# Two graph layers: softmax attention, then degree-scaled edge message sums

A Trainium2 kernel in raw Bass, and a series of changes to it. Each change is traced through the code, then its result is given.

The kernel runs two graph layers over 500 tiles of 100 nodes, taken as 50 batches of ten tiles, and reads a window of 128 edges for each tile. In each layer the vector engine makes statistics, membership masks and sums, the scalar engine applies the normalising relu and copies PSUM banks out, and the tensor engine transposes, projects and aggregates. Buffers are split by batch parity or by pair parity, and the eight PSUM banks are shared by name among several uses. Counted semaphores order the engines: in the batches most waiters compute their threshold from the batch number, the raises per batch and the position inside the batch. `steps` unrolls the first and last batches around a hardware loop of two batches, and `long_tiles` handles the tiles in its list chunk by chunk after each layer's batches.

## The inputs

The reference program's inputs, by name, type and shape:

~~~text
x: float32 [50000, 128]
src: int32 [50000]
dst: int32 [50000]
edge_attr_64: float32 [50000, 64]
L0_gnn_Wq: float32 [128, 128]
L0_gnn_bq: float32 [128]
L0_gnn_Wk: float32 [128, 128]
L0_gnn_bk: float32 [128]
L0_gnn_Wv: float32 [128, 128]
L0_gnn_bv: float32 [128]
L0_gnn_Wskip: float32 [128, 128]
L0_gnn_bskip: float32 [128]
L1_gnn_W_kernel: float32 [128, 256]
L1_gnn_W_bias: float32 [256]
L1_gnn_We_kernel: float32 [64, 128]
L1_gnn_We_bias: float32 [128]
~~~

## The kernel

This version passes the check below. Parts that the changes do not touch are left out, as marked.

~~~python
from contextlib import ExitStack
import numpy as np
import concourse.bass as bass
from concourse import mybir
from concourse.alu_op_type import AluOpType as ALU
F32 = mybir.dt.float32
BF16 = mybir.dt.bfloat16
I32 = mybir.dt.int32
ACT = mybir.ActivationFunctionType
AX_X = mybir.AxisListType.X
N, D, E, HEADS, DE = 50000, 128, 50000, 4, 64
CH = D // HEADS
NODES = 100
TILES = N // NODES
WIN = 128
B = 10
BATCHES = TILES // B
PAIRS = B // 2
BH = B * HEADS
FIRST = PAIRS - 1
EPS = 1e-5
BIG = 3.0e38
SCALE = 1.0 / float(np.sqrt(CH))
ROWS = 125
EROWS = E // ROWS
TG = TILES // ROWS
RSQRT_BITS = float(0x5F3759DF)
NEWTON = 3
N_IDX, N_SEG, N_STAT, N_TILE, N_MID, N_FIN = 4, 3, 4 + 3 * NEWTON, 3 * PAIRS, 4, 4 * PAIRS
N_OUT = 3 * PAIRS
def fin_count(j, n):
    return n + 1 if j == 0 else 4 + 8 * ((j - 1) // 2) + 2 * n + (j - 1) % 2 + 1
STAT_STEPS = N_STAT + 1
T_DVE = (STAT_STEPS + 8, STAT_STEPS + 6)
T_ACT = (3, 2)
T_PE = (2, 2)
C_DVE = (STAT_STEPS + 16, STAT_STEPS + 4)
C_ACT = (4, 2)
C_PE = (5, 2)
NEVER = 2.0 * TILES
class Batch:
    def __init__(self, off, i=None):
        self.off, self.i = off, i
    def plus(self, n):
        return Batch(self.off + n, self.i)
    @property
    def par(self):
        return self.off % 2
    @property
    def known(self):
        return self.i is None
    def count(self, per, n):
        return self.off * per + n if self.known else self.i * (2 * per) + (self.off * per + n)
    def half(self, per, n):
        return (self.off // 2) * per + n if self.known else self.i * per + ((self.off // 2) * per + n)
def wait(eng, sem, value):
    if isinstance(value, int) and value <= 0:
        return
    eng.wait_ge(sem, value)
def pairs_ahead(k, j):
    return k.plus(j // PAIRS), j % PAIRS
def exists(k):
    return not k.known or 0 <= k.off < BATCHES
def steps(eng, body, first, last):
    inner = first + 3
    rounds = (last - 4 - inner) // 2
    for n in range(first, inner):
        body(Batch(n))
    with eng.Fori(0, rounds) as i:
        for n in (inner, inner + 1):
            body(Batch(n, i))
    for n in range(inner + 2 * rounds, last + 1):
        body(Batch(n))
def build(nc, x, edges, ea, Wq, bq, Wk, bk, Wv, bv, Ws, bs, W1, b1, We, be, out):
    x1 = nc.dram_tensor("x1_rows", (N, D), F32, kind="Internal").ap()
    starts_dram = nc.dram_tensor("window_starts", (2 * TG, ROWS), I32, kind="Internal").ap()
    with ExitStack() as ctx:
        def sb(name, shape, dt=F32):
            return ctx.enter_context(nc.sbuf_tensor("sb_" + name, shape, dt))
        def bank(name):
            return ctx.enter_context(nc.psum_tensor("ps_" + name, [128, 512], F32))
        def sem(name):
            return ctx.enter_context(nc.semaphore(name))
# ... lines 84 to 177 left out
        att = sb("att", [NODES, 2, 2, D])
        xo = sb("xo", [NODES, 2, B, D])
        eaw = sb("eaw", [128, 2, B, 128])
        aggT = sb("aggT", [128, 2, 3, NODES])
        yself = att[:, 0]
        deg = sb("deg", [NODES, 2, 1])
        banks = [bank(f"b{n}") for n in range(8)]
        ps_hT, ps_qkv = banks[0:2], banks[2:4]
        ps_dv, ps_misc, ps_agg, ps_mT = banks[4], banks[5], banks[6], banks[7]
        ps_pair = [ps_agg, ps_mT]
        ps_t1, ps_self, ps_msg = banks[0:2], banks[2:4], [banks[4], banks[6]]
        const_load = sem("const_load")
        const_made = sem("const_made")
        bias_step = sem("bias_step")
        bias_placed = sem("bias_placed")
        search = sem("search")
        heads_load = sem("heads_load")
        heads_spread = sem("heads_spread")
        rows_gather = sem("rows_gather")
# ... lines 197 to 206 left out
                def s(name):
                    return sem(f"L{n}_{name}")
# ... lines 209 to 241 left out
                def s(name):
                    return sem(f"L{n}_long_{name}")
# ... lines 244 to 263 left out
        def long_tiles(eng, L, S, before, chunk, after):
            for p in range(2):
                eng.wait_ge(L.stored[p], 16 * (BATCHES // 2))
            eng.wait_ge(list_step, 12)
            count = eng.value_load(long_count[0:1, 0:1], min_val=0, max_val=TILES)
            cursor = eng.alloc_register(f"L{S.n}_cursor_{eng.engine.name}")
            chunks = eng.alloc_register(f"L{S.n}_chunks_{eng.engine.name}")
            eng.reg_mov(cursor, 0)
            eng.reg_mov(chunks, 1)
            for primed, by in S.first[eng.engine.name]:
                eng.sem_inc(primed, by)
            with eng.If(count > 0):
                with eng.Fori(1, count + 1) as i:
                    tile = eng.value_load(next_long[0:1, bass.ds(eng.snap(cursor), 1)], min_val=0, max_val=TILES - 1)
                    first = eng.value_load(first_chunk[0:1, bass.ds(tile, 1)], min_val=0, max_val=EROWS - 1)
                    end = eng.value_load(end_chunk[0:1, bass.ds(tile, 1)], min_val=1, max_val=EROWS)
                    if before:
                        before(i, tile, eng.snap(chunks))
                    with eng.Fori(first, end) as c:
                        if chunk:
                            chunk(c, tile, eng.snap(chunks))
                        eng.reg_add(chunks, chunks, 1)
                    if after:
                        after(i, tile, eng.snap(chunks))
                    eng.reg_mov(cursor, tile + 1)
        @block.sync
        def _(sp):
# ... lines 291 to 300 left out
            with nc.allow_non_contiguous_dma(reason="400 words, once"):
                sp.dma_start(heads_i[:], edges.rearrange("(r c) two -> r c two", c=ROWS)[:, 0, 1:2]
                             .rearrange("r o -> o r")).then_inc(heads_load, 16)
            sp.dma_start(all_e[:], edges.rearrange("(r c) two -> r (c two)", c=EROWS)).then_inc(all_edges_load, 16)
            sp.wait_ge(list_step, 1)
            with nc.allow_non_contiguous_dma(reason="a word a partition, once"):
                sp.dma_start(next_e[0:ROWS - 1, :], edges.rearrange("(r c) two -> r c two", c=EROWS)[1:ROWS, 0, 1:2]
                             ).then_inc(all_edges_load, 16)
            sp.wait_ge(search, 9)
            sp.dma_start(starts_dram, st_i[:]).then_inc(starts_out, 16)
            sp.wait_ge(starts_out, 16)
            sp.dma_start(starts[0:1, 0:2 * TILES], starts_dram.rearrange("(o g) r -> o (g r)", o=1)
                         ).then_inc(starts_in, 16)
            sp.wait_ge(bias_step, 7)
            sp.dma_start(bsplit[0:3, :], bpart[0:1, :, :]).then_inc(bias_placed, 16)
            sp.dma_start(weaug[DE:DE + 1, :], bmsg[:]).then_inc(bias_placed, 16)
            sp.wait_ge(starts_in, 16)
            def batch_starts(k):
                _, found = nc.values_load_multi_w_load_instructions(
                    starts[0:1, bass.ds(k.count(B, 0), B)], engines=(sp.engine,), min_val=0, max_val=E - WIN,
                    skip_runtime_bounds_check_because="counts of edges, held to E - WIN where they were made")
                return found
            def windows(k):
                p = k.par
                wait(sp, L0.idx, k.plus(-2).count(N_IDX, 2))
                sp.wait_ge(starts_in, 16)
                for t, start in enumerate(batch_starts(k)):
                    sp.dma_start(rows_i[t:t + 1, p, :],
                                 edges[bass.ds(start, WIN), :].rearrange("(o e) two -> o (e two)", o=1)
                                 ).then_inc(L0.win[p], 16)
            def features(k):
                p = k.par
                wait(sp, L1.agg, k.plus(-2).count(B, B))
                sp.wait_ge(starts_in, 16)
                for t, start in enumerate(batch_starts(k)):
                    sp.dma_start(eaw[:, p, t, 0:DE], ea[bass.ds(start, WIN), :]).then_inc(L1.ea[p], 16)
            def nodes(L, k, table, part):
                p = k.par
                first, last = ((0, 2 * FIRST), (2 * FIRST, B))[part]
                wait(sp, L.tile, k.plus(-2).count(N_TILE, 3 * last // 2))
                rows = table[bass.ds(k.count(B * NODES, first * NODES), (last - first) * NODES), :]
                sp.dma_start(xn[:, p, first:last, :], rows.rearrange("(t n) d -> n t d", n=NODES)
                             ).then_inc(L.xn[part][p], 16)
            def store(L, k, table, done_sem, per):
                p = k.par
                sp.wait_ge(done_sem, k.count(per, per))
                rows = table[bass.ds(k.count(B * NODES, 0), B * NODES), :]
                sp.dma_start(rows.rearrange("(t n) d -> n t d", n=NODES), xo[:, p, :, :]).then_inc(L.stored[p], 16)
            def step(L, table, to, done, per, k):
                if exists(k.plus(1)):
                    nodes(L, k.plus(1), table, 1)
# ... lines 352 to 367 left out
            def long_rows(L, S, table):
                def before(i, tile, n):
                    sp.wait_ge(S.dve_tile, i * T_DVE[S.n])
                    sp.sem_inc(S.go, 1)
                    sp.dma_start(xn[:, 0, 0, :], table[bass.ds(tile * NODES, NODES), :]).then_inc(S.rows, 16)
                return before
            def long_edges(S):
                def chunk(c, tile, n):
                    sp.wait_ge(S.dve, n * C_DVE[S.n])
                    sp.sem_inc(S.go, 1)
                    sp.dma_start(chunk_e[:], edges[bass.ds(c * ROWS, ROWS), :]).then_inc(S.edges, 16)
                    if S is S1:
                        sp.dma_start(eaw[0:ROWS, 0, 0, 0:DE], ea[bass.ds(c * ROWS, ROWS), :]).then_inc(S.feat, 16)
                return chunk
            def long_store(S, to):
                def after(i, tile, n):
                    sp.wait_ge(S.dve_tile, i * T_DVE[S.n] + T_DVE[S.n])
                    sp.sem_inc(S.go, 1)
                    sp.dma_start(to[bass.ds(tile * NODES, NODES), :], xo[:, 0, 0, :]).then_inc(S.stored, 16)
                    sp.wait_ge(S.stored, i * 16)
                    sp.sem_inc(S.go, 1)
                return after
# ... lines 390 to 450 left out
        def _(dve):
# ... lines 452 to 511 left out
            def list_long_tiles():
# ... lines 513 to 518 left out
                dve.wait_ge(falls_summed, 1)
                dve.tensor_scalar(unsorted[:, 0:1], ps_mT[0:1, 0:1], 1.0, None, ALU.min).then_inc(list_step, 1)
                dve.wait_ge(list_step, 4)
                dve.tensor_scalar(unsorted[:, 1:2], unsorted[:, 0:1], -1.0, 1.0, ALU.mult, ALU.add)
# ... lines 523 to 539 left out
            def idx_rows(k):
                p = k.par
                dve.wait_ge(L0.win[p], k.half(16 * B, 16 * B))
                wait(dve, L0.turned_idx, k.plus(-2).count(1, 1))
                wait(dve, L0.spread, k.plus(-2).count(1, 1))
                pairs = rows_i[:, p, :].rearrange("b (e two) -> b e two", two=2)
                dve.tensor_copy(rows_f[:, p, 0, :], pairs[:, :, 0]).then_inc(L0.idx, 1)
                dve.tensor_scalar(rows_f[:, p, 1, :], pairs[:, :, 1], n0tab[:, bass.ds(k.count(1, 0), 1)], None,
                                  ALU.subtract).then_inc(L0.idx, 1)
            def idx_cols(k):
                dve.wait_ge(L0.turned_idx, k.count(1, 1))
                cols = bass.ds(k.count(B, 0), B)
                dve.tensor_copy(src_all[:, cols], ps_misc[:, 0:B]).then_inc(L0.idx, 1)
                dve.tensor_copy(drel_all[:, cols], ps_misc[:, B:2 * B]).then_inc(L0.idx, 1)
            def gather_cols(L, k):
                dve.wait_ge(L0.idx, k.count(N_IDX, 3))
                wait(dve, L.gat[k.par], k.half(16 * B, 0))
                dve.tensor_scalar(src_idx[:, k.par, :], src_all[:, bass.ds(k.count(B, 0), B)], 0, None, ALU.add
                                  ).then_inc(L.cols, 1)
            def segment_mask(k):
                p = k.par
                dve.wait_ge(L0.spread, k.count(1, 1))
                wait(dve, L0.seg, k.plus(-1).count(N_SEG, N_SEG))
                dve.tensor_copy(drep[:], ps_misc[0:BH, 0:WIN]).then_inc(L0.seg, 1)
                dve.wait_ge(L0.seg, k.count(N_SEG, 1))
                dve.tensor_tensor(dne[:], drep[:, 1:WIN], drep[:, 0:WIN - 1], ALU.not_equal).then_inc(L0.seg, 1)
                dve.wait_ge(L0.seg, k.count(N_SEG, 2))
                dve.tensor_scalar(segm[:, p, 1:WIN], dne[:], -BIG, None, ALU.mult).then_inc(L0.seg, 1)
            def members(L, k, first, last, used):
                p, tiles = k.par, last - first
                dve.wait_ge(L0.idx, k.count(N_IDX, 4))
                wait(dve, L.agg, used)
                dve.tensor_tensor(member[:, p, first:last, :],
                                  drel_all[:, bass.ds(k.count(B, first), tiles)].unsqueeze(2)
                                  .to_broadcast([128, tiles, NODES]),
                                  iota[:].unsqueeze(1).to_broadcast([128, tiles, NODES]), ALU.is_equal
                                  ).then_inc(L.member, 1)
            def source_stats(L, k):
                p = k.par
                dve.wait_ge(L.gat[p], k.half(16 * B, 16 * B))
                wait(dve, L.stat, k.plus(-2).count(N_STAT, 1))
                for t in range(B):
                    ins = dve.bn_stats(st[:, p, B + t, :], xs[:, p, t, :])
                ins.then_inc(L.bn, 1)
            def node_stats(L, k, part):
                p = k.par
                first, last = ((0, 2 * FIRST), (2 * FIRST, B))[part]
                dve.wait_ge(L.xn[part][p], k.half(16, 16))
                if part == 0:
                    wait(dve, L.stat, k.plus(-2).count(N_STAT, 1))
                for t in range(first, last):
                    ins = dve.bn_stats(st[0:NODES, p, t, :], xn[:, p, t, :])
                if part == 1:
                    ins.then_inc(L.bn, 1)
            def stat_math(n, p, c):
                if n == 0:
# ... lines 596 to 617 left out
            def stat_step(L, k, n):
                if n == 0:
                    dve.wait_ge(L.bn, k.count(2, 2))
                    wait(dve, L.shift, k.plus(-1).count(1, 1))
                else:
                    dve.wait_ge(L.stat, k.count(N_STAT, n))
                if n == N_STAT - 1:
                    wait(dve, L.relu, k.plus(-2).count(2 * B, 2 * B))
                stat_math(n, k.par, slice(0, 2 * B)).then_inc(L.shift if n == N_STAT else L.stat, 1)
            def all_stats(L, k):
                source_stats(L, k)
                node_stats(L, k, 0)
                node_stats(L, k, 1)
                for n in range(N_STAT + 1):
                    stat_step(L, k, n)
# ... lines 633 to 641 left out
            def below_max(k):
                p = k.par
                dve.wait_ge(L0.maxT, k.count(1, 1))
                wait(dve, L0.exp, k.plus(-1).count(1, 1))
                dve.tensor_tensor(dl[:], alpha[:, p, 0:BH], ps_misc[:, 0:BH], ALU.subtract).then_inc(L0.mid, 1)
            def weigh(k):
                p = k.par
# ... lines 649 to 704 left out
                def stats(*numbers):
                    for n in numbers:
                        if nxt:
                            stat_step(L0, k.plus(1), n)
# ... lines 709 to 763 left out
            def sum_step(k, j, n):
                p, q = k.par, (k.par * PAIRS + j) % 2
                t2 = slice(2 * j, 2 * j + 2)
                a = ps_self[q][0:NODES, 0:2 * D].rearrange("n (t c) -> n t c", t=2)
                m = ps_msg[q][0:NODES, 0:2 * (D + 4)].rearrange("n (t c) -> n t c", t=2)
                if n == 0:
                    dve.wait_ge(L1.qkv, k.count(B, 2 * j + 2))
                    wait(dve, L1.tile, k.count(N_OUT, 3 * j))
                    dve.tensor_tensor(yself[:], xn[:, p, t2, :], a, ALU.add).then_inc(L1.tile, 1)
                elif n == 1:
                    dve.tensor_scalar(deg[:], m[:, :, D:D + 1], 1.0, None, ALU.max).then_inc(L1.tile, 1)
                else:
                    dve.wait_ge(L1.tile, k.count(N_OUT, 3 * j + 2))
                    if j == 0:
                        wait(dve, L1.stored[p], k.half(16, 0))
                    for t in range(2):
                        ins = dve.scalar_tensor_tensor(xo[:, p, 2 * j + t, :], m[:, t, 0:D], deg[:, t, :],
                                                       yself[:, t, :], ALU.mult, ALU.add)
                    ins.then_inc(L1.tile, 1)
            def step1(k):
                nxt, nxt2 = (exists(k.plus(n)) for n in (1, 2))
                def sums(j, first):
                    for n in range(3):
                        sum_step(k, j, n)
                        if nxt and first is not None:
                            stat_step(L1, k.plus(1), first + n)
                if nxt2:
                    gather_cols(L1, k.plus(2))
                if nxt:
                    node_stats(L1, k.plus(1), 0)
                sums(0, None)
                if nxt:
                    node_stats(L1, k.plus(1), 1)
                    stat_step(L1, k.plus(1), 0)
                sums(1, 1)
                if nxt:
                    for n in range(4, 9):
                        stat_step(L1, k.plus(1), n)
                    for n in range(9, STAT_STEPS):
                        stat_step(L1, k.plus(1), n)
                sums(2, None)
                if nxt:
                    members(L1, k.plus(1), 0, B, k.plus(-1).count(B, B))
                sums(3, None)
                sums(4, None)
                if nxt2:
                    source_stats(L1, k.plus(2))
            def long_node_stats(S):
                def before(i, tile, n):
                    base = i * T_DVE[S.n]
                    dve.wait_ge(S.rows, i * 16)
                    dve.bn_stats(st[0:NODES, 0, 0, :], xn[:, 0, 0, :]).then_inc(S.dve_tile, 1)
                    for m in range(STAT_STEPS):
                        dve.wait_ge(S.dve_tile, base + (1 + m))
                        stat_math(m, 0, slice(0, 1)).then_inc(S.dve_tile, 1)
                    dve.memset(acc[:], 0.0).then_inc(S.dve_tile, 1)
                    dve.memset(run_max[:], -BIG).then_inc(S.dve_tile, 1)
                    dve.wait_ge(S.pe_tile, i * T_PE[S.n] + 2)
                    if S is S0:
                        ins = dve.tensor_tensor(xsk[:, 0, 0, :], xn[:, 0, 0, :], ps_dv[0:NODES, 0:D], ALU.add)
                    else:
                        ins = dve.tensor_tensor(yself[:, 0, :], xn[:, 0, 0, :], ps_self[0][0:NODES, 0:D], ALU.add)
                    ins.then_inc(S.dve_tile, 1)
                return before
            def long_members(S, tile, n):
                base = n * C_DVE[S.n]
                dve.wait_ge(S.edges, n * 16)
                dve.tensor_scalar(chunk_d[:], chunk_e[:, 1:2], n0all[0:ROWS, bass.ds(tile, 1)], None, ALU.subtract
                                  ).then_inc(S.dve, 1)
                dve.wait_ge(S.dve, base + 1)
                dve.tensor_scalar(member[0:ROWS, 0, 0, :], iota[0:ROWS, :], chunk_d[:], None, ALU.is_equal
                                  ).then_inc(S.dve, 1)
            def long_source_stats(S, n, first):
                base = n * C_DVE[S.n] + first
                dve.wait_ge(S.gathered, n * 16)
# ... lines 839 to 842 left out
            def long_chunk0(c, tile, n):
# ... lines 844 to 855 left out
                for h in range(HEADS):
                    ins = dve.scalar_tensor_tensor(masked[:, h, :], member[0:ROWS, 0, 0, :], alpha[0:ROWS, 0, h:h + 1],
                                                   outside[:], ALU.mult, ALU.add)
                ins.then_inc(S.dve, 1)
                dve.wait_ge(S.pe, n * C_PE[0] + 3)
                dve.tensor_reduce(chunk_max[:], ps_agg[0:NODES, 0:HEADS * ROWS].rearrange("n (h e) -> n h e", h=HEADS),
# ... lines 862 to 883 left out
                dve.wait_ge(S.pe, n * C_PE[0] + 5)
                dve.tensor_tensor(acc[:], acc[:], ps_agg[0:NODES, 0:D + HEADS], ALU.add).then_inc(S.dve, 1)
            def long_finish0(i, tile, n):
                S, base = S0, i * T_DVE[0] + (STAT_STEPS + 4)
# ... lines 888 to 898 left out
            def long_chunk1(c, tile, n):
                long_members(S1, tile, n)
                long_source_stats(S1, n, 2)
                dve.wait_ge(S1.pe, n * C_PE[1] + 2)
                dve.tensor_tensor(acc[:], acc[:], ps_msg[0][0:NODES, 0:D + HEADS], ALU.add).then_inc(S1.dve, 1)
# ... lines 904 to 906 left out
                dve.wait_ge(S1.dve_tile, i * T_DVE[1] + (STAT_STEPS + 5))
                dve.scalar_tensor_tensor(xo[:, 0, 0, :], acc[:, 0:D], deg[:, 0, :], yself[:, 0, :],
                                         ALU.mult, ALU.add).then_inc(S1.dve_tile, 1)
            long_tiles(dve, L0, S0, long_node_stats(S0), long_chunk0, long_finish0)
            dve.wait_ge(long_done[0], 1)
            for n in range(2):
                gather_cols(L1, Batch(n))
            members(L1, Batch(0), 0, B, 0)
            all_stats(L1, Batch(0))
            source_stats(L1, Batch(1))
            steps(dve, step1, 0, BATCHES - 1)
            long_tiles(dve, L1, S1, long_node_stats(S1), long_chunk1, long_finish1)
        @block.scalar
        def _(act):
            def relu_tile(L, k, j, t, freed_sem, freed):
                p, q, n = k.par, (k.par * PAIRS + j) % 2, 2 * j + t
                if n == 0:
                    act.wait_ge(L.shift, k.count(1, 1))
                wait(act, freed_sem, freed)
                nc.scalar.activation(hn[:, q, t, :], xn[:, p, n, :], ACT.Relu,
                                     scale=rstd[0:NODES, p, n:n + 1], bias=shift[0:NODES, p, n:n + 1]
                                     ).then_inc(L.relu, 1)
                nc.scalar.activation(hs[:, q, t, :], xs[:, p, n, :], ACT.Relu,
                                     scale=rstd[:, p, B + n:B + n + 1], bias=shift[:, p, B + n:B + n + 1]
                                     ).then_inc(L.relu, 1)
            def relu_pair(L, k, j, freed_sem, freed):
                for t in range(2):
                    relu_tile(L, k, j, t, freed_sem, freed)
            def copy_hT(k, j):
                q = (k.par * PAIRS + j) % 2
                act.wait_ge(L0.hT, k.count(PAIRS, j + 1))
                wait(act, L0.dv, k.plus(-1).count(PAIRS, j + 1))
                src = ps_hT[q][:, :].rearrange("c (t s n) -> c t s n", t=2, s=2)
                nc.scalar.copy(hT[:, j, :, 0, 0:NODES], src[:, :, 0, 0:NODES])
                nc.scalar.copy(hT[:, j, :, 1, :], src[:, :, 1, :]).then_inc(L0.hT_sb, 1)
            def copy_qkv(k, j):
                p = k.par
                for t in range(2 * j, 2 * j + 2):
                    act.wait_ge(L0.qkv, k.count(B, t + 1))
                    if t == 0:
                        wait(act, L0.mid, k.plus(-2).count(N_MID, 4))
                    nc.scalar.copy(qkv[:, p, t, :], ps_qkv[t % 2][:, 0:3 * D]).then_inc(L0.qkv_sb, 1)
            def copy_memberT(k, g):
                t, n = 4 * g, min(4, B - 4 * g)
                act.wait_ge(L0.mT, k.count(3, g + 1))
                if g == 0:
                    wait(act, L0.dv, k.plus(-2).count(PAIRS, PAIRS))
                nc.scalar.copy(memberT[:, k.par, t:t + n, :],
                               ps_mT[0:NODES, 0:n * WIN].rearrange("n (t e) -> n t e", e=WIN)).then_inc(L0.mT_sb, 1)
            def exps(k):
                p = k.par
                act.wait_ge(L0.mid, k.count(N_MID, 3))
                wait(act, L0.agg, k.plus(-2).count(PAIRS, PAIRS))
                nc.scalar.activation(vw[:, p, :, D:D + HEADS], dl[:].rearrange("e (t h) -> e t h", h=HEADS),
                                     ACT.Exp, scale=SCALE).then_inc(L0.exp, 1)
            def step0(k):
                this, prev = exists(k), exists(k.plus(-1))
                for j in range(PAIRS):
                    ahead, a = pairs_ahead(k, j + 1)
                    if exists(ahead) and (this or a >= 1):
                        copy_hT(ahead, a)
                    if this and j == 0:
                        copy_memberT(k, 0)
                    ahead, a = pairs_ahead(k, j + 2)
                    if exists(ahead) and (this or a >= 2):
                        relu_pair(L0, ahead, a, L0.hT, ahead.count(PAIRS, a - 1))
                    if this and j == 0:
                        copy_memberT(k, 1)
                    if prev and j == 1:
                        exps(k.plus(-1))
                    if this:
                        copy_qkv(k, j)
                    if this and j == 0:
                        copy_memberT(k, 2)
            act.wait_ge(zeroed, 11)
            relu_pair(L0, Batch(0), 0, L0.hT, 0)
            copy_hT(Batch(0), 0)
            relu_pair(L0, Batch(0), 1, L0.hT, 0)
            steps(act, step0, 0, BATCHES)
            def copy_agg(k, t):
                act.wait_ge(L1.agg, k.count(B, t + 1))
                wait(act, L1.qkv, k.count(B, t - 1))
                nc.scalar.copy(aggT[:, t % 2, :, :],
                               ps_t1[t % 2][:, 0:3 * NODES].rearrange("c (s n) -> c s n", s=3)
                               ).then_inc(L1.hT_sb, 1)
            def step1(k):
                for j in range(PAIRS):
                    for t in range(2):
                        ahead, a = pairs_ahead(k, j + 2)
                        if exists(ahead):
                            relu_tile(L1, ahead, a, t, L1.agg, ahead.count(B, 2 * a - 3 + t))
                        ahead, a = pairs_ahead(k, j + 1)
                        if exists(ahead):
                            copy_agg(ahead, 2 * a + t)
            def long_turned_rows(S):
                def before(i, tile, n):
                    act.wait_ge(S.dve_tile, i * T_DVE[S.n] + (1 + STAT_STEPS))
                    nc.scalar.activation(hn[:, 0, 0, :], xn[:, 0, 0, :], ACT.Relu, scale=rstd[0:NODES, 0, 0:1],
                                         bias=shift[0:NODES, 0, 0:1]).then_inc(S.act_tile, 1)
                    act.wait_ge(S.pe_tile, i * T_PE[S.n] + 1)
                    nc.scalar.copy(hT[:, 0, 0, 0, 0:NODES], ps_hT[0][:, 0:NODES]).then_inc(S.act_tile, 1)
                    if S is S0:
                        act.wait_ge(S.pe_tile, i * T_PE[0] + 2)
                        nc.scalar.copy(qkv[0:NODES, 0, 0, 0:D], ps_qkv[0][0:NODES, 0:D]).then_inc(S.act_tile, 1)
                return before
            def long_relu(S, n):
                act.wait_ge(S.dve, n * C_DVE[S.n] + (STAT_STEPS + 4 - S.n))
                nc.scalar.activation(hs[0:ROWS, 0, 0, :], xs[0:ROWS, 0, 0, :], ACT.Relu, scale=rstd[0:ROWS, 0, 1:2],
                                     bias=shift[0:ROWS, 0, 1:2]).then_inc(S.act, 1)
            def long_chunk0(c, tile, n):
                long_relu(S0, n)
                act.wait_ge(S0.pe, n * C_PE[0] + 1)
                nc.scalar.copy(hT[:, 0, 0, 1, 0:ROWS], ps_hT[0][:, 0:ROWS])
                nc.scalar.copy(memberT[:, 0, 0, 0:ROWS], ps_mT[0:NODES, 0:ROWS]).then_inc(S0.act, 1)
                act.wait_ge(S0.pe, n * C_PE[0] + 2)
                nc.scalar.copy(qkv[0:ROWS, 0, 0, D:3 * D], ps_qkv[1][0:ROWS, 0:2 * D]).then_inc(S0.act, 1)
# ... lines 1023 to 1026 left out
            def long_chunk1(c, tile, n):
                long_relu(S1, n)
                act.wait_ge(S1.pe, n * C_PE[1] + 1)
                nc.scalar.copy(aggT[:, 0, 1:3, :], ps_t1[1][:, 0:2 * NODES].rearrange("c (s n) -> c s n", s=2)
                               ).then_inc(S1.act, 1)
# ... lines 1032 to 1040 left out
        def _(pe):
# ... lines 1042 to 1045 left out
            pe.wait_ge(search, 8)
            nc.tensor.transpose(ps_misc[0:2 * TG, 0:ROWS], st_f[:], ident[0:ROWS, 0:ROWS]).then_inc(starts_turned, 1)
            pe.wait_ge(list_step, 3)
            nc.tensor.matmul(ps_mT[0:1, 0:1], falls_any[:], ones[0:ROWS, 0:1], start=True, stop=True
# ... lines 1050 to 1055 left out
            def turn_idx(k):
                p = k.par
                pe.wait_ge(L0.idx, k.count(N_IDX, 2))
                if k.known and k.off < 3:
                    wait(pe, L0.idx, k.plus(-1).count(N_IDX, N_IDX))
                wait(pe, L0.seg, k.plus(-2).count(N_SEG, 1))
                pe.sem_inc(L0.small_turn, 1)
                nc.tensor.transpose(ps_misc[:, 0:B], rows_f[:, p, 0, :], ident[0:B, 0:B])
                nc.tensor.transpose(ps_misc[:, B:2 * B], rows_f[:, p, 1, :], ident[0:B, 0:B]
                                    ).then_inc(L0.turned_idx, 1)
            def spread_rows(k):
                wait(pe, L0.mid, k.plus(-2).count(N_MID, 3))
                if k.known and k.off < 2:
                    pe.wait_ge(L0.idx, k.plus(1).count(N_IDX, N_IDX))
                nc.tensor.matmul(ps_misc[0:BH, 0:WIN], rep[:], rows_f[:, k.par, 1, :], start=True, stop=True
                                 ).then_inc(L0.spread, 1)
            def turn_members(k, g):
                p, t = k.par, 4 * g
                if g < 2:
                    pe.wait_ge(L0.member, k.count(2, g + 1))
                wait(pe, L0.mT_sb, k.count(3, g))
                if g == 0:
                    wait(pe, L0.fin, k.plus(-2).count(N_FIN, fin_count(3, 2)))
                for n in range(min(4, B - t)):
                    last = nc.tensor.transpose(ps_mT[0:NODES, n * WIN:(n + 1) * WIN], member[:, p, t + n, :], ident[:])
                last.then_inc(L0.mT, 1)
            def turn_h(k, j):
                q = (k.par * PAIRS + j) % 2
                pe.wait_ge(L0.relu, k.count(2 * B, 4 * j + 4))
                wait(pe, L0.hT_sb, k.count(PAIRS, j - 1))
                out4 = ps_hT[q][:, :].rearrange("c (t s n) -> c t s n", t=2, s=2)
                for t in range(2):
                    nc.tensor.transpose(out4[:, t, 0, 0:NODES], hn[:, q, t, :], ident[0:NODES, 0:NODES])
                    last = nc.tensor.transpose(out4[:, t, 1, :], hs[:, q, t, :], ident[:])
                last.then_inc(L0.hT, 1)
            def project(k, j):
                pe.wait_ge(L0.hT_sb, k.count(PAIRS, j + 1))
                for t in range(2):
                    n = 2 * j + t
                    wait(pe, L0.qkv_sb, k.count(B, n - 1))
                    nc.tensor.matmul(ps_qkv[n % 2][:, 0:D], hT[:, j, t, 0, :], w0[:, 0, :], start=True, stop=False)
                    nc.tensor.matmul(ps_qkv[n % 2][:, 0:D], ones_b[:], bsplit[:, 0:D], start=False, stop=True)
                    kv = ps_qkv[n % 2][:, D:3 * D]
                    nc.tensor.matmul(kv, hT[:, j, t, 1, :], w0[:, 1:3, :].rearrange("c j n -> c (j n)"),
                                     start=True, stop=False)
                    nc.tensor.matmul(kv, ones_b[:], bsplit[:, D:3 * D], start=False, stop=True
                                     ).then_inc(L0.qkv, 1)
            def skip_and_qe(k, j):
                p = k.par
                pe.wait_ge(L0.qkv_sb, k.count(B, 2 * j + 2))
                if j == 0:
                    pe.wait_ge(L0.mT_sb, k.count(3, 3))
                    wait(pe, L0.tile, k.plus(-1).count(N_TILE, N_TILE))
                else:
                    pe.wait_ge(L0.tile, k.count(N_TILE, 3 * j - 1))
                for t in range(2):
                    sk = ps_dv[:, t * D:(t + 1) * D]
                    nc.tensor.matmul(sk, hT[:, j, t, 0, :], w0[:, 3, :], start=True, stop=False)
                    nc.tensor.matmul(sk, ones_b[:], bsplit[:, 3 * D:4 * D], start=False, stop=True)
                for t in range(2):
                    last = nc.tensor.matmul(ps_dv[:, (2 + t) * D:(3 + t) * D], memberT[:, p, 2 * j + t, :],
                                            qkv[0:NODES, p, 2 * j + t, 0:D], start=True, stop=True)
                last.then_inc(L0.dv, 1)
            def turn_alpha(k):
                pe.wait_ge(L0.tile, k.count(N_TILE, N_TILE))
                if exists(k.plus(3)):
                    pe.wait_ge(L0.idx, k.plus(3).count(N_IDX, N_IDX))
                elif exists(k.plus(1)):
                    pe.wait_ge(L0.seg, k.plus(1).count(N_SEG, 1))
                nc.tensor.transpose(ps_misc[:, 0:WIN], alpha[:, k.par, :], ident[:]).then_inc(L0.aT, 1)
            def turn_max(k):
                pe.wait_ge(L0.mid, k.count(N_MID, 2))
                pe.sem_inc(L0.small_turn, 1)
                nc.tensor.transpose(ps_misc[:, 0:BH], smax[:], ident[0:BH, 0:BH]).then_inc(L0.maxT, 1)
            def aggregate(k, j):
                p = k.par
                pe.wait_ge(L0.mid, k.count(N_MID, 4))
                if j == 1 and exists(k.plus(1)):
                    pe.wait_ge(L0.mT_sb, k.plus(1).count(3, 3))
                wait(pe, L0.fin, k.count(N_FIN, fin_count(j - 2, 2)) if j > 1 else
                     k.plus(-1).count(N_FIN, fin_count((4, 3)[j], 2)))
                for t in range(2):
                    last = nc.tensor.matmul(ps_pair[j % 2][0:NODES, t * (D + 4):(t + 1) * (D + 4)],
                                            member[:, p, 2 * j + t, :], vw[:, p, 2 * j + t, :],
                                            start=True, stop=True)
                last.then_inc(L0.agg, 1)
            def step0(k):
                this, prev = exists(k), exists(k.plus(-1))
                for j in range(PAIRS):
                    ahead, a = pairs_ahead(k, j + 1)
                    if this and exists(ahead):
                        turn_h(ahead, a)
                    if this and j == 0:
                        turn_members(k, 0)
                    if prev and j > 2:
                        aggregate(k.plus(-1), 2 * j - 5)
                        aggregate(k.plus(-1), 2 * j - 4)
                    behind, a = pairs_ahead(k, j - 1)
                    if exists(behind) and (this or j == 0):
                        skip_and_qe(behind, a)
                    if this and j == 0:
                        turn_members(k, 1)
                    if prev and j == 1:
                        turn_max(k.plus(-1))
                    if prev and j == 2:
                        aggregate(k.plus(-1), 0)
                    if j == 2 and exists(k.plus(1)):
                        spread_rows(k.plus(1))
                    if this:
                        project(k, j)
                    if this and j == 0:
                        turn_members(k, 2)
                    if j == 3 and exists(k.plus(3)):
                        turn_idx(k.plus(3))
                    if prev and j == 0:
                        turn_alpha(k.plus(-1))
            for n in range(2):
                turn_idx(Batch(n))
            spread_rows(Batch(0))
            turn_idx(Batch(2))
            turn_h(Batch(0), 0)
            steps(pe, step0, 0, BATCHES)
            def turn_and_sum(k, t):
                p, q = k.par, (k.par * PAIRS + t // 2) % 2
                pe.wait_ge(L1.relu, k.count(2 * B, 2 * t + 2))
                if t == 0:
                    pe.wait_ge(L1.member, k.count(1, 1))
                    pe.wait_ge(L1.ea[p], k.half(16 * B, 16 * B))
                wait(pe, L1.hT_sb, k.count(B, t - 1))
                ps = ps_t1[t % 2]
                nc.tensor.transpose(ps[:, 0:NODES], hn[:, q, t % 2, :], ident[0:NODES, 0:NODES])
                nc.tensor.matmul(ps[:, NODES:2 * NODES], hs[:, q, t % 2, :], member[:, p, t, :], start=True, stop=True)
                nc.tensor.matmul(ps[:, 2 * NODES:3 * NODES], eaw[:, p, t, :], member[:, p, t, :],
                                 start=True, stop=True).then_inc(L1.agg, 1)
            def project1(k, t):
                j, q = t // 2, (k.par * PAIRS + t // 2) % 2
# ... lines 1192 to 1200 left out
            def step1(k):
                for j in range(PAIRS):
                    ahead, a = pairs_ahead(k, j + 1)
                    for t in range(2):
                        project1(k, 2 * j + t)
                        if exists(ahead):
                            turn_and_sum(ahead, 2 * a + t)
            def long_rows_projected(S):
                def before(i, tile, n):
                    pe.wait_ge(S.act_tile, i * T_ACT[S.n] + 1)
                    nc.tensor.transpose(ps_hT[0][:, 0:NODES], hn[:, 0, 0, :], ident[0:NODES, 0:NODES]
                                        ).then_inc(S.pe_tile, 1)
                    pe.wait_ge(S.act_tile, i * T_ACT[S.n] + 2)
                    rows = hT[:, 0, 0, 0, 0:NODES]
                    if S is S0:
                        targets = ((ps_qkv[0], w0[:, 0, :], 0), (ps_dv, w0[:, 3, :], 3 * D))
                    else:
                        targets = ((ps_self[0], w1[:, 0:D], 4 * D),)
                    for to, w, b in targets:
                        nc.tensor.matmul(to[0:NODES, 0:D], rows, w, start=True, stop=False)
                        last = nc.tensor.matmul(to[0:NODES, 0:D], ones_b[:, 0:NODES], bsplit[:, b:b + D],
                                                start=False, stop=True)
                    last.then_inc(S.pe_tile, 1)
                return before
            def long_chunk0(c, tile, n):
# ... lines 1226 to 1265 left out
_ORDER = ["x", "edges", "edge_attr_64", "L0_gnn_Wq", "L0_gnn_bq", "L0_gnn_Wk", "L0_gnn_bk", "L0_gnn_Wv", "L0_gnn_bv",
          "L0_gnn_Wskip", "L0_gnn_bskip", "L1_gnn_W_kernel", "L1_gnn_W_bias", "L1_gnn_We_kernel", "L1_gnn_We_bias"]
def kernel(**inputs):
# ... lines 1269 to 1274 left out
    args = [nc.dram_tensor(n, a.shape, mybir.dt.from_np(a.dtype), kind="ExternalInput").ap() for n, a in ins.items()]
    out = nc.dram_tensor("out_rows", (N, D), F32, kind="ExternalOutput").ap()
# ... lines 1277 to 1280 left out
~~~

## The check

Each version is built for the chip and then run in the instruction-level simulator with its race detector on. The run must end, and the outputs must be finite and agree with the reference within bounds. A version can fail by a data race (a PSUM bank conflict among them), a semaphore race, a deadlock, NaN or inf, wrong values, a read of memory that it has not written, or a refusal by the build. The simulator fills memory that was never written with NaN and refuses most reads of bytes that still belong to an earlier tile.

## Change 1, to the kernel above

~~~diff
--- before.py
+++ after.py
@@ -574,13 +574,15 @@
                                   .to_broadcast([128, tiles, NODES]),
                                   iota[:].unsqueeze(1).to_broadcast([128, tiles, NODES]), ALU.is_equal
                                   ).then_inc(L.member, 1)
-            def source_stats(L, k):
-                p = k.par
-                dve.wait_ge(L.gat[p], k.half(16 * B, 16 * B))
-                wait(dve, L.stat, k.plus(-2).count(N_STAT, 1))
-                for t in range(B):
+            def source_stats(L, k, first=0, last=B):
+                p = k.par
+                if first == 0:
+                    dve.wait_ge(L.gat[p], k.half(16 * B, 16 * B))
+                    wait(dve, L.stat, k.plus(-2).count(N_STAT, 1))
+                for t in range(first, last):
                     ins = dve.bn_stats(st[:, p, B + t, :], xs[:, p, t, :])
-                ins.then_inc(L.bn, 1)
+                if last == B:
+                    ins.then_inc(L.bn, 1)
             def node_stats(L, k, part):
                 p = k.par
                 first, last = ((0, 2 * FIRST), (2 * FIRST, B))[part]
@@ -781,14 +783,12 @@
                                                        yself[:, t, :], ALU.mult, ALU.add)
                     ins.then_inc(L1.tile, 1)
             def step1(k):
-                nxt, nxt2 = (exists(k.plus(n)) for n in (1, 2))
+                nxt, nxt2, nxt3 = (exists(k.plus(n)) for n in (1, 2, 3))
                 def sums(j, first):
                     for n in range(3):
                         sum_step(k, j, n)
                         if nxt and first is not None:
                             stat_step(L1, k.plus(1), first + n)
-                if nxt2:
-                    gather_cols(L1, k.plus(2))
                 if nxt:
                     node_stats(L1, k.plus(1), 0)
                 sums(0, None)
@@ -801,13 +801,17 @@
                         stat_step(L1, k.plus(1), n)
                     for n in range(9, STAT_STEPS):
                         stat_step(L1, k.plus(1), n)
+                if nxt3:
+                    gather_cols(L1, k.plus(3))
                 sums(2, None)
                 if nxt:
                     members(L1, k.plus(1), 0, B, k.plus(-1).count(B, B))
                 sums(3, None)
+                if nxt2:
+                    source_stats(L1, k.plus(2), 0, 5)
                 sums(4, None)
                 if nxt2:
-                    source_stats(L1, k.plus(2))
+                    source_stats(L1, k.plus(2), 5, B)
             def long_node_stats(S):
                 def before(i, tile, n):
                     base = i * T_DVE[S.n]
@@ -913,6 +917,7 @@
                 gather_cols(L1, Batch(n))
             members(L1, Batch(0), 0, B, 0)
             all_stats(L1, Batch(0))
+            gather_cols(L1, Batch(2))
             source_stats(L1, Batch(1))
             steps(dve, step1, 0, BATCHES - 1)
             long_tiles(dve, L1, S1, long_node_stats(S1), long_chunk1, long_finish1)
~~~

The change issues layer 1's `gather_cols` three batches ahead instead of two, primes `Batch(2)` before the loop, and splits `source_stats` into two halves around `sums(4, None)`. Two things are to be checked: whether `src_idx` and `xs` of a parity are free of their earlier batch's users when the earlier gather proceeds, and whether `L1.bn` still rises once per `source_stats` batch, after all its `bn_stats`.

`gather_cols` rewrites `src_idx[:, k.par, :]` behind `wait(dve, L.gat[k.par], k.half(16 * B, 0))`: 160 for `Batch(2)` and `Batch(3)`, the ten landed gathers of batches 0 and 1. `source_stats` of those batches met that count earlier, so nothing stalls. Priming covers batches 0 to 2; `step1(0)` to `step1(46)` cover 3 to 49. On `xs`, `stat_step(L1, k.plus(1), 0)` confirms batch k+1's `bn_stats` reads before `gather_cols(L1, k.plus(3))`. Relu reads cannot hang on `L1.cols` alone: the passing kernel raises it for k+2 at the head of `step1(k)`, with no wait for relu of batch k's later tiles, so the gathers, which are left out, must wait for relu themselves. Raising it sooner leaves that wait in place.

The first half of `source_stats` has `last` 5 and raises nothing; the second raises `L.bn` on tile 9, the last of the ten in VectorE's queue, strict FIFO by the Trainium skill's page "PSUM — Partial Sum Buffer". `stat_step(L1, k.plus(1), 0)` wants 2k+4; sources and nodes of batches 0 to k+1 give k+2 each. The gather wait now precedes `sums(4, None)`, but ACT's last relu of batch k needs `L1.agg` no higher than 10k+7, reached before the `L1.qkv` that `sums(3, None)` awaited.

Verdict: it passes the check.

Result: the version passed the check.

## Change 2, on top of change 1

~~~diff
--- before.py
+++ after.py
@@ -983,10 +983,15 @@
                         copy_qkv(k, j)
                     if this and j == 0:
                         copy_memberT(k, 2)
+                    if prev and j == 1:
+                        exps(k.plus(-1))
+                if exists(k.plus(1)):
+                    copy_memberT(k.plus(1), 0)
             act.wait_ge(zeroed, 11)
             relu_pair(L0, Batch(0), 0, L0.hT, 0)
             copy_hT(Batch(0), 0)
             relu_pair(L0, Batch(0), 1, L0.hT, 0)
+            copy_memberT(Batch(0), 0)
             steps(act, step0, 0, BATCHES)
             def copy_agg(k, t):
                 act.wait_ge(L1.agg, k.count(B, t + 1))
@@ -996,13 +1001,13 @@
                                ).then_inc(L1.hT_sb, 1)
             def step1(k):
                 for j in range(PAIRS):
-                    for t in range(2):
-                        ahead, a = pairs_ahead(k, j + 2)
-                        if exists(ahead):
-                            relu_tile(L1, ahead, a, t, L1.agg, ahead.count(B, 2 * a - 3 + t))
-                        ahead, a = pairs_ahead(k, j + 1)
-                        if exists(ahead):
-                            copy_agg(ahead, 2 * a + t)
+                    ahead, a = pairs_ahead(k, j + 2)
+                    if exists(ahead):
+                        relu_pair(L1, ahead, a, L1.agg, ahead.count(B, 2 * a - 2))
+                    ahead, a = pairs_ahead(k, j + 1)
+                    if exists(ahead):
+                        copy_agg(ahead, 2 * a)
+                        copy_agg(ahead, 2 * a + 1)
             def long_turned_rows(S):
                 def before(i, tile, n):
                     act.wait_ge(S.dve_tile, i * T_DVE[S.n] + (1 + STAT_STEPS))
~~~

The change adds calls of `exps` and `copy_memberT` to the scalar engine's layer-0 sequence, and regroups its layer-1 `step1` by pairs with one `L1.agg` threshold per pair. Two things are to be checked: whether `relu_pair`'s `L1.agg` threshold covers the last reads of the `hn` and `hs` slots it rewrites, and whether `L0.mT_sb` and `L0.exp` rise per batch by what their waiters count.

`relu_pair` for pair a rewrites `hn[:, q]` and `hs[:, q]`, last used by the pair two before, tiles 2a-4 and 2a-3. `turn_and_sum` reads both and raises `L1.agg` once per tile, so `ahead.count(B, 2 * a - 2)` means tile 2a-3 is done; at a = 0 it is 10k-2, the end of the previous batch's pair 3. This place holds.

`copy_memberT(k, 0)` stays in `step0` at `j == 0`, and the diff calls it again for `Batch(0)` before `steps` and for k+1 after each step. `L0.mT_sb` rises by 4 where `turn_members` counts 3, and `exps` raises `L0.exp` twice. For batch 0 both copies wait for `L0.mT` at 1 and write `memberT[:, 0, 0:4, :]`, with only `copy_hT` between. The newest ACT work these waits vouch for is relu of pair 1, through `turn_h`'s `L0.relu` at 8. The two writes race.

A second fault is that the first copy's raise lets `turn_members(0, 1)` write `ps_mT` under the second copy's read. That needs PE to advance; the two writes conflict without it.

Verdict: it fails with a data race.

Result: the version failed with a data race.

~~~text
RaceCondition: Single-core race (core 0)
WRITE(sb_memberT) without proper synchronization with prior op WRITE(sb_memberT) which is Activation instruction #11, but this WRITE is only synchronized with Activation instructions through #10.
Prior Instruction I-7071 : ACT TensorCopy wait:S[L0_member_turned]>=1 out=[dt.float32@sb_memberT_set:[[2560, 100], [1, 512]]] in=[dt.float32@ps_b7_set:[[512, 100], [1, 512]]]  update:S[L0_member_turned_copied]++1
Current Instruction I-7076 : ACT TensorCopy wait:S[L0_member_turned]>=1 out=[dt.float32@sb_memberT_set:[[2560, 100], [1, 512]]] in=[dt.float32@ps_b7_set:[[512, 100], [1, 512]]]  update:S[L0_member_turned_copied]++1
~~~

## Change 3, on top of change 1

~~~diff
--- before.py
+++ after.py
@@ -1158,27 +1158,26 @@
                     behind, a = pairs_ahead(k, j - 1)
                     if exists(behind) and (this or j == 0):
                         skip_and_qe(behind, a)
-                    if this and j == 0:
-                        turn_members(k, 1)
-                    if prev and j == 1:
-                        turn_max(k.plus(-1))
-                    if prev and j == 2:
-                        aggregate(k.plus(-1), 0)
                     if j == 2 and exists(k.plus(1)):
                         spread_rows(k.plus(1))
                     if this:
                         project(k, j)
                     if this and j == 0:
                         turn_members(k, 2)
-                    if j == 3 and exists(k.plus(3)):
+                    if j == 2 and exists(k.plus(3)):
                         turn_idx(k.plus(3))
                     if prev and j == 0:
                         turn_alpha(k.plus(-1))
+                    if prev and j == 1:
+                        turn_max(k.plus(-1))
+                if exists(k.plus(1)):
+                    turn_members(k.plus(1), 0)
             for n in range(2):
                 turn_idx(Batch(n))
             spread_rows(Batch(0))
             turn_idx(Batch(2))
             turn_h(Batch(0), 0)
+            turn_members(Batch(0), 0)
             steps(pe, step0, 0, BATCHES)
             def turn_and_sum(k, t):
                 p, q = k.par, (k.par * PAIRS + t // 2) % 2
~~~

The change reorders the tensor engine's layer-0 `step0`: it edits the calls of `turn_members`, `turn_max` and `aggregate`, and issues `turn_idx` at `j == 2`. Two things are to be checked: whether each batch gets every `turn_members` group and every `aggregate` pair exactly once, in the order `L0.mT` and `L0.agg` count, and whether `ps_misc` has been read out before `turn_idx` writes it.

`turn_members(k, 0)` stays in `step0` at `j == 0`, and the diff calls it again for `Batch(0)` before `steps` and for k+1 after each step. Group 0 is transposed twice, group 1 never, and pair 0 is never aggregated. In batch 0 the primed call raises `L0.mT` to 1. The repeat finds `L0.member` already at 1, and its `wait(pe, L0.mT_sb, k.count(3, g))` has value 0, so it rewrites `ps_mT` at once.

ACT's `copy_memberT(0, 0)` waits for `L0.mT` at 1, which the primed call supplies. The `copy_hT(0, 1)` ahead of it waits for `turn_h(0, 1)`, which PE issues before the repeat. Nothing orders that read against the repeat's four transposes, both on partitions 0 to 99; the Trainium skill's page "PSUM — Partial Sum Buffer" calls this a collision. The missing group and pair matter only later, at `copy_memberT(0, 1)` and in `step0(1)`.

`turn_idx(k+3)` follows `spread_rows(k+1)` on `ps_misc` and waits for `L0.seg` at 3(k+1)+1, that batch's `drep` copy. That place holds.

Verdict: it fails with a data race.

Result: the version failed with a data race.

~~~text
PsumBankConflict: PSUM bank conflict (core 0): Activation READ(ps_b7) and the earlier PE WRITE(ps_b7) both use PSUM bank 7, partitions 0-31, and nothing orders them: the earlier instruction is PE instruction #26 and engine Activation is only synchronized with PE instructions through #22. Two engines may not access one 2048-byte PSUM bank within the same 32-partition quadrant at the same time, reads included and whether or not their bytes overlap (here partitions 0-99 on PE and 0-99 on Activation): the bank is one single-ported RAM per partition and the hardware does not arbitrate. On trn2 the NEFF runs to completion and NRT reports TRAINIUM_NC_ERROR_TYPE_PSUM_COLLISION (NRT_EXEC_COMPLETED_WITH_ERR, code 1004), a colliding read can return corrupted data and a colliding Activation or DVE write is mostly dropped; measured for every pairing of a PE write, an Activation read or write and a DVE read or write in one block, clean across quadrants and across banks. Order the two with a semaphore wait, or put them on different banks. (neuron-cc's scheduler fences such pairs, in a pass concourse does not run; Tile serializes the accesses to each PSUM bank.)
[cut]
~~~

## Change 4, to the kernel above

~~~diff
--- before.py
+++ after.py
@@ -966,18 +966,18 @@
                     if exists(ahead) and (this or a >= 1):
                         copy_hT(ahead, a)
                     if this and j == 0:
-                        copy_memberT(k, 0)
+                        copy_memberT(k, 1)
                     ahead, a = pairs_ahead(k, j + 2)
                     if exists(ahead) and (this or a >= 2):
                         relu_pair(L0, ahead, a, L0.hT, ahead.count(PAIRS, a - 1))
-                    if this and j == 0:
-                        copy_memberT(k, 1)
-                    if prev and j == 1:
-                        exps(k.plus(-1))
                     if this:
                         copy_qkv(k, j)
                     if this and j == 0:
                         copy_memberT(k, 2)
+                    if prev and j == 1:
+                        exps(k.plus(-1))
+                if exists(k.plus(1)):
+                    copy_memberT(k.plus(1), 0)
             act.wait_ge(zeroed, 11)
             relu_pair(L0, Batch(0), 0, L0.hT, 0)
             copy_hT(Batch(0), 0)
~~~

The change reorders the scalar engine's layer-0 `step0`, placing `copy_memberT` of group 0 at the end of the preceding step and `exps` after `copy_qkv`. Two things are to be checked: whether groups 0, 1 and 2 of every batch, the first included, are each copied once in the order `L0.mT` and `L0.mT_sb` count, and whether `exps` in its later place closes no circle of waits.

Before `steps`, ACT issues two `relu_pair` calls and one `copy_hT`, and no `copy_memberT`. The call at the end of a step serves k+1, so batches from 1 on get groups 0, 1, 2 in order, while batch 0 gets only 1 and 2. In `step0(0)` ACT's first call of `copy_memberT` is therefore `copy_memberT(0, 1)`, which waits for `L0.mT` at 2.

PE's `turn_members(0, 0)` raises `L0.mT` to 1. Its `turn_members(0, 1)`, which would raise it to 2, waits for `L0.mT_sb` at 1. `copy_memberT` raises that count, and its first call is the one waiting for 2. With `L0.mT` at 1 and `L0.mT_sb` at 0 each side waits for the other, and `project(0, 0)` and `copy_qkv(0, 0)` stand behind them.

`exps(k-1)` reads `dl`, made after `turn_max(k-1)`. Its new place also needs `project(k, 1)`, which PE issues directly after `turn_max(k-1)` and which waits only for `L0.hT_sb` at 5k+2 and `L0.qkv_sb` at 10k+2, both raised by ACT earlier. That move closes no circle.

Verdict: it deadlocks.

Result: the version deadlocked.

~~~text
DeadlockException: Deadlock detected!
simulate(): machine quiescent with 52 timeline(s) still parked — deadlock:
  core 0 I-2165: parked on SemWait { wait: SyncWait { sync_type: semaphore, id: 140, ant_name: Some("L0_relu_done"), wait_mode: sem_ge_imm, wait_value: Some(12), wait_reg: None }, receive_overhead_ns: 8 }
  core 0 I-3344: parked on SemWait { wait: SyncWait { sync_type: semaphore, id: 147, ant_name: Some("L0_skip_and_qe_ready"), wait_mode: sem_ge_imm, wait_value: Some(1), wait_reg: None }, receive_overhead_ns: 11 }
  core 0 I-445: parked on SemWait { wait: SyncWait { sync_type: semaphore, id: 148, ant_name: Some("L0_tile_step"), wait_mode: sem_ge_imm, wait_value: Some(12), wait_reg: None }, receive_overhead_ns: 0 }
[cut]
~~~
